# A change to a kernel

A Trainium2 kernel in raw Bass for eight cores. Each change is traced through the code before it is run; then its result is given, and at the end why.

## The inputs

From the reference program:

~~~python
kernel_name = 'mk_seq_preln_d1_jaxref_2048_b43df5'
~~~

The reference program's inputs, by name, type and shape, before any split over the cores:

~~~text
L0_attn_x: float32 [4, 4096, 2048]
L0_attn_Wq: float32 [2048, 2048]
L0_attn_bq: float32 [2048]
L0_attn_Wk: float32 [2048, 2048]
L0_attn_bk: float32 [2048]
L0_attn_Wv: float32 [2048, 2048]
L0_attn_bv: float32 [2048]
L0_attn_Wo: float32 [2048, 2048]
L0_attn_bo: float32 [2048]
L0_ffn_w_gate: float32 [8192, 2048]
L0_ffn_w_up: float32 [8192, 2048]
L0_ffn_w_down: float32 [2048, 8192]
~~~

## The kernel

This version passes the check below. Parts that the changes do not touch are left out, as marked.

~~~python
import numpy as np
from contextlib import ExitStack
import concourse.bass as bass
import concourse.mybir as mybir
from concourse.bass_utils import run_bass_kernel_spmd
F32 = mybir.dt.float32
BF16 = mybir.dt.bfloat16
FP8 = mybir.dt.float8e4
I32 = mybir.dt.int32
AF = mybir.ActivationFunctionType
ALU = mybir.AluOpType
AX = mybir.AxisListType
D = 2048
S = 4096
NH = 16
DH = 128
DF = 8192
OWN = 2048
NIC = D // 128
NTB = OWN // 128
NW = OWN // 512
NT = S // 128
# ... lines 23 to 35 left out
RND = float(3 * 2 ** 22)
# ... lines 37 to 39 left out
class Serial:
    def __init__(self, eng, sem):
        self.eng, self.sem, self.n = eng, sem, 0
    def step(self, inst):
        inst.then_inc(self.sem, 1)
        self.n += 1
        return inst
    def settle(self):
        if self.n:
            self.eng.wait_ge(self.sem, self.n)
def build():
    nc = bass.Bass("TRN2", target_bir_lowering=False)
    st = ExitStack()
    def din(name, shape):
        return nc.dram_tensor(name, shape, F32, kind="ExternalInput")
# ... lines 55 to 59 left out
    d_bias = din("bias", [128, 4 * NH])
    d_bvb = din("bvb", [128, D])
# ... lines 62 to 65 left out
    d_pos = din("pos", [128, 160])
    d_qpos = din("qpos", [128, 128])
    d_jcol = din("jcol", [128, 4])
    d_ident = din("ident", [128, 128])
    d_out = nc.dram_tensor("out", [OWN, D], F32, kind="ExternalOutput")
    d_qT = nc.dram_tensor("qTd", [NH, 128, OWN], BF16)
    d_kT = nc.dram_tensor("kTd", [NH, 128, S], BF16)
    d_v = nc.dram_tensor("vd", [S, D], BF16)
    d_x1 = nc.dram_tensor("x1d", [OWN, D], F32)
    d_h = nc.dram_tensor("hd", [NW, DF // 512, 128, 2048], F32)
    d_wdt = nc.dram_tensor("wdtd", [4, 8, 128, 4096], FP8)
    def sem(name):
        return st.enter_context(nc.semaphore(name))
# ... lines 79 to 82 left out
    ps = nc.alloc_psum_tensor("ps", [128, 4096], F32)
    pb = [ps[:, i * 512:(i + 1) * 512] for i in range(8)]
    g_identf = const("g_identf", 0, [128, 128], F32)
    g_identb = const("g_identb", 512, [128, 128], BF16)
    g_onesb = const("g_onesb", 768, [128, 128], BF16)
    g_ones128 = const("g_ones128", 1024, [128, 128], F32)
# ... lines 89 to 91 left out
    g_swn, g_inv, g_rnd, g_nrnd = g_mean[:, 0:3], g_mean[:, 3:6], g_mean[:, 6:7], g_mean[:, 7:8]
    g_rec127 = const("g_rec127", 1728, [128, 1], F32)
    g_jcol = const("g_jcol", 1760, [128, 4], F32)
    g_bias = const("g_bias", 1792, [128, 4 * NH], F32)
# ... lines 96 to 102 left out
    bvb = rest("bvb", 49152, [128, D], F32)
# ... lines 104 to 109 left out
    qposb = rest("qposb", 70400, [128, 128], F32)
    c_pos = rest("c_pos", 73728, [128, 160], F32)
# ... lines 112 to 130 left out
    m_c = sem("m_c")
    m_id = sem("m_id")
    m_bv = sem("m_bv")
    m_x = [sem("m_x0"), sem("m_x1")]
    m_wv = [sem(f"m_wv{c}") for c in range(4)]
# ... lines 136 to 195 left out
    def half(name, off, shape, dt):
# ... lines 197 to 253 left out
    HEADS = [(slice(0, FIRST), nrm[:, 0:2 * NH].rearrange("p (a h) -> p a h", a=2)[:, :, 0:FIRST]),
             (slice(FIRST, NH), nrm[:, 0:2 * NH].rearrange("p (a h) -> p a h", a=2)[:, :, FIRST:NH])]
# ... lines 256 to 267 left out
    with nc.Block() as block:
        @block.sync
        def _(Y):
            def head_load(h):
# ... lines 272 to 281 left out
                    Y.wait_ge(t_pv, PER * (h - 1))
                for part in range(4):
                    src = d_v.ap()[part * 1024:(part + 1) * 1024, h * 128:(h + 1) * 128]
                    Y.dma_start(vb[sl][:, part * 1024:(part + 1) * 1024].rearrange("p (kb d) -> p kb d", kb=8),
# ... lines 286 to 298 stand in the diff
            for u in range(NU):
                h, w, key = UNITS[u]
                Y.wait_ge(v_ro, u + 1)
                dst = (d_kT if key else d_qT).ap()[h, :, w * 512:(w + 1) * 512]
                Y.dma_start(dst, ro[u % 4][:]).then_inc(m_ro[u % 4], 16)
# ... lines 304 to 326 left out
            for b in range(NTB):
# ... lines 328 to 330 left out
                if b >= 2:
                    Y.dma_start(d_x1.ap()[(b - 2) * 128:(b - 1) * 128, :], x1b[b % 2][:]).then_inc(m_x1[b % 2], 16)
            for b in (NTB - 2, NTB - 1):
                Y.wait_ge(v_x1, 4 * (b + 1))
                Y.dma_start(d_x1.ap()[b * 128:(b + 1) * 128, :], x1b[b % 2][:]).then_inc(m_x1[b % 2], 16)
            for i in range(2):
                Y.wait_ge(m_x1[i], 16 * (NTB // 2))
        @block.gpsimd
        def _(G):
# ... lines 340 to 394 left out
        def _(T):
# ... lines 396 to 403 left out
            for kind, i, c in SEQ:
                if kind == "T":
# ... lines 406 to 409 left out
                    for ic in range(NIC):
                        tr = T.transpose(pb[ic // 8].bitcast(BF16)[:, (ic % 8) * 128:(ic % 8 + 1) * 128],
# ... lines 412 to 421 left out
                for ic in range(NIC):
                    at = ((i // 4) * NIC + ic) * 512 + (i % 4) * 128
                    mm = T.matmul(pb[2 + n % 6], xT[:, at:at + 128], wv[c][:, ic * 512:(ic + 1) * 512],
# ... lines 425 to 427 left out
            for u in range(NU):
# ... lines 429 to 438 left out
                for ic in range(NIC):
                    at = (w * NIC + ic) * 512
                    mm = T.matmul(pb[2 + u % 4], wh[g % 3][:, ic * 128:(ic + 1) * 128], xT[:, at:at + 512],
# ... lines 442 to 447 left out
            def score(i):
# ... lines 449 to 457 left out
                for other in range(2):
                    at = (16 * other + j) * 128
                    mm = T.matmul(pb[2 * (i % 2) + other][:, c0:512], kb[sl][:, at:at + 128],
                                  qb[sl][:, t * 512 + c0:(t + 1) * 512], start=True, stop=True)
                mm.then_inc(t_qk, 1)
            def value(i):
# ... lines 464 to 475 left out
                for other in range(2):
                    at = (16 * other + j) * 128
                    E = Eb[i % NE][:, 512 * other + c0:512 * (other + 1)]
                    T.matmul(pb[4 + b % 2][:, c0:512], vb[sl][:, at:at + 128], E, start=(j == 0 and other == 0),
                             stop=(last and other == 1))
                    mm = T.matmul(pb[6 + b % 2][:, c0:512], g_onesb[:], E, start=(j == 0 and other == 0),
                                  stop=(last and other == 1))
                mm.then_inc(t_pv, 1)
            def transposes(b):
# ... lines 485 to 488 left out
                for ic in range(NIC):
                    tr = T.transpose(pb[6 + ic // 8].bitcast(BF16)[:, (ic % 8) * 128:(ic % 8 + 1) * 128],
# ... lines 491 to 499 left out
            T.matmul(pb[0][:, 0:3], g_ones128[:], tot[:], start=True, stop=True).then_inc(t_tot, 1)
            T.wait_ge(v_ctx, 4 * NH)
            T.wait_ge(m_wo, 64)
            for b in range(NTB):
                for c in range(4):
# ... lines 505 to 509 left out
                    for h in range(NH):
                        at = ((b // 4) * NIC + h) * 512 + (b % 4) * 128
                        mm = T.matmul(pb[u % 6], ctxT[:, at:at + 128], Wo[:, h * D + c * 512:h * D + (c + 1) * 512],
                                      start=(h == 0), stop=(h == NH - 1))
                    mm.then_inc(t_o, 1)
                    if c == 0 and b >= 2:
                        transposes(b - 2)
            transposes(NTB - 2)
            transposes(NTB - 1)
        @block.scalar
        def _(A):
            own = Serial(A, a_own0)
            def bounds(part):
                cols, both = HEADS[part]
# ... lines 524 to 526 left out
                A.activation(nrm[:, 2 * NH:3 * NH][:, cols], nrm[:, 2 * NH:3 * NH][:, cols], AF.Exp, bias=0.0,
                             scale=0.5).then_inc(a_bnd, 1)
            def norm(i):
                A.wait_ge(v_stat, i + 1)
                own.step(A.activation(lnr[:, i:i + 1], lnr[:, i:i + 1], AF.Ln))
                own.settle()
                A.activation(lnr[:, i:i + 1], lnr[:, i:i + 1], AF.Exp, bias=0.0, scale=-0.5).then_inc(a_rstd, 1)
                A.wait_ge(v_shift, i + 1)
                if i >= 2:
                    A.wait_ge(t_tr, i - 1)
                A.activation(xn[i % 2][:], xb[i % 2][:], AF.Identity, bias=lnsh[:, i:i + 1],
                             scale=lnr[:, i:i + 1]).then_inc(a_norm, 1)
# ... lines 539 to 550 stand in the diff
            A.activation(r_S[:], c_w2[:], AF.Sin).then_inc(a_sin, 1)
            A.wait_ge(v_arg, 2)
            A.activation(r_C[:], c_w2[:], AF.Sin).then_inc(a_sin, 1)
            for u in range(NU):
                h, w, key = UNITS[u]
                at = (3 if key else 1) * NH + h
# ... lines 557 to 561 left out
                src = pb[2 + u % 4]
                A.activation(qs[u % 2][0:64, :], src[64:128, :], AF.Identity, bias=g_bias[0:64, at:at + 1])
                A.activation(qs[u % 2][64:128, :], src[0:64, :], AF.Identity, bias=g_bias[64:128, at:at + 1]).then_inc(a_sw, 1)
# ... lines 565 to 570 left out
            own = Serial(A, a_own3)
            def sums(b):
                A.wait_ge(v_x1, 4 * b + 4)
                own.settle()
                own.step(A.activation(dump[:], x1b[b % 2][:], AF.Identity, accum_out=sw[0][:, b:b + 1]))
                own.settle()
                A.activation(dump[:], x1b[b % 2][:], AF.Square, accum_out=sw[1][:, b:b + 1]).then_inc(a_sum, 1)
                A.wait_ge(a_sum, b + 1)
            def centre(b):
                A.wait_ge(v_var, b + 1)
                own.step(A.activation(sw[3][:, b:b + 1], sw[3][:, b:b + 1], AF.Ln))
                own.settle()
# ... lines 583 to 591 left out
            def evict(b):
                A.wait_ge(t_xi, b + 1)
                at = (b // 4) * NIC * 512
                dst = ctxT[:, at:at + 8 * 512].rearrange("p (c t) -> p c t", c=8)[:, :, (b % 4) * 128:(b % 4 + 1) * 128]
# ... lines 596 to 598 left out
            for i, (h, t, j) in enumerate(PAIRS):
# ... lines 600 to 603 left out
                src = ps[:, 1024 * (i % 2):1024 * (i % 2 + 1)]
# ... lines 605 to 615 left out
        def _(V):
# ... lines 617 to 629 left out
            def stats(i):
                e = i % 2
                V.wait_ge(m_x[e], 16 * (i // 2 + 1))
                own.settle()
                for s in range(4):
                    own.step(V.bn_stats(ln6[e][:, 6 * s:6 * s + 6], xb[e][:, s * 512:(s + 1) * 512]))
                own.settle()
                own.step(V.bn_aggr(lnmv[:, 2 * i:2 * i + 2], ln6[e][:]))
                own.settle()
                V.tensor_scalar(lnr[:, i:i + 1], lnmv[:, 2 * i + 1:2 * i + 2], 1e-5, None, ALU.add).then_inc(v_stat, 1)
            def shift(i):
                V.wait_ge(a_rstd, i + 1)
                V.scalar_tensor_tensor(lnsh[:, i:i + 1], lnmv[:, 2 * i:2 * i + 1], -1.0, lnr[:, i:i + 1], ALU.mult,
                                       ALU.mult).then_inc(v_shift, 1)
# ... lines 644 to 694 left out
            def table(b):
                o, at = b // 16, (b % 16) * 128
# ... lines 697 to 704 left out
            def chain(s):
                if s == 0:
                    freq()
                elif s < 5:
                    angle(s - 1, True, False)
                elif s == 5:
                    V.wait_ge(a_sin, 1)
                    angle(0, False, True)
                elif s < 9:
# ... lines 714 to 718 left out
            def value_out(n, c):
                V.wait_ge(t_v, n + 1)
                if n == 0:
                    V.wait_ge(m_bv, 16)
                if n >= 4:
                    V.wait_ge(m_vs[n % 4], 16 * (n // 4))
                V.tensor_tensor(vs[n % 4][:], pb[2 + n % 6], bvb[:, c * 512:(c + 1) * 512], ALU.add).then_inc(v_v, 1)
            def bounds(part):
                cols, both = HEADS[part]
                per_head = g_nmax[:].rearrange("p (h k) -> p h k", h=NH)[:, cols, :]
                nk, nq, half_log = nrm[:, 0:NH][:, cols], nrm[:, NH:2 * NH][:, cols], nrm[:, 2 * NH:3 * NH][:, cols]
                V.wait_ge(v_nm, LASTM[part])
                own.step(V.tensor_reduce(nk, per_head[:, :, 0:8], AX.X, ALU.max))
                own.settle()
                V.tensor_reduce(nq, per_head[:, :, 8:12], AX.X, ALU.max).then_inc(v_bnd, 1)
                V.wait_ge(a_bnd, 2 * part + 1)
                V.tensor_tensor(half_log, nk, nq, ALU.add).then_inc(v_bnd, 1)
                V.wait_ge(a_bnd, 2 * part + 2)
                V.tensor_scalar(g_negB[:, cols], half_log, -SCALE, None, ALU.mult).then_inc(v_negB, 1)
            def norm_max(u):
                V.wait_ge(t_nm, u + 1)
                V.tensor_reduce(g_nmax[:, column(u):column(u) + 1], pb[6 + u % 2], AX.X, ALU.max).then_inc(v_nm, 1)
            stats(0)
            shift(0)
# ... lines 743 to 755 stand in the diff
                    chain(n - 66)
                if 96 <= n < 112:
                    table(n - 80)
                n += 1
            for u in range(NU):
                h, w, key = UNITS[u]
                e, o, at = u % 2, w // 4, (w % 4) * 512
                V.wait_ge(a_sw, u + 1)
                bc = (2 if key else 0) * NH + h
                V.scalar_tensor_tensor(t1[e][:], pb[2 + u % 4], g_bias[:, bc:bc + 1], tabC[o][:, at:at + 512], ALU.add,
                                       ALU.mult).then_inc(v_t1, 1)
                V.tensor_tensor(qs[e][:], qs[e][:], tabS[o][:, at:at + 512], ALU.mult).then_inc(v_t2, 1)
# ... lines 768 to 776 left out
                V.tensor_tensor(ro[u % 4][:], t1[e][:], qs[e][:], ALU.add).then_inc(v_ro, 1)
# ... lines 778 to 781 left out
            own = Serial(V, v_own3)
            def mask(i):
                b, c0 = 4 * PAIRS[i][0] + PAIRS[i][1], first_col(i)
                V.wait_ge(a_exp, i + 1)
                E = columns(Eb[i % NE][:], c0, 128)
                V.tensor_tensor(E, E, g_masks[:].rearrange("p (a q) -> p a q", a=2), ALU.mult).then_inc(v_mask, 1)
            def invert(b, part):
# ... lines 789 to 791 left out
                sl = slice(256 * part, 256 * part + 256)
                V.reciprocal(rec[b % 2][:, sl], pb[6 + b % 2][:, sl]).then_inc(v_rec, 1)
            def context(b):
                at = ((b % 4) * NIC + b // 4) * 512
# ... lines 796 to 834 left out
            def evict(b):
                V.wait_ge(t_xi, b + 1)
                at = ((b // 4) * NIC + 8) * 512
                dst = ctxT[:, at:at + 8 * 512].rearrange("p (c t) -> p c t", c=8)[:, :, (b % 4) * 128:(b % 4 + 1) * 128]
# ... lines 839 to 885 left out
    NQ = 2 * (DF // 256)
    def place(name, off, shape, dt):
        return nc.alloc_sbuf_tensor_at(name, shape, dt, offset=XBASE + off)
    hacc = place("hacc", 199136, [128, OWN], F32)
    diag = [place(f"diag{i}", 207328 + 512 * i, [128, 128], F32) for i in range(2)]
    colg = place("colg", 208352, [128, NTB], F32)
    colu = place("colu", 208416, [128, NTB], F32)
    with nc.Block() as block:
# ... lines 894 to 899 left out
        sg = [place(f"sg{i}", 184320 + 2048 * i, [128, 512], F32) for i in range(3)]
        hb = [place(f"hb{i}", 190464 + 2048 * i, [128, 512], F32) for i in range(4)]
        m_wf = [sem(f"m_wf{i}") for i in range(3)]
        m_wds = [sem("m_wds0"), sem("m_wds1")]
        m_h = [sem(f"m_h{i}") for i in range(4)]
# ... lines 905 to 911 left out
        a_tern = sem("a_tern")
        v_cmb = sem("v_cmb")
        v_xs = sem("v_xs")
        t_m = sem("t_m")
        a_cp = sem("a_cp")
        v_s = sem("v_s")
        v_p = sem("v_p")
# ... lines 919 to 922 left out
        v_max = sem("v_max")
        PROD = [(5, "B11", "c"), (6, "B22", "d"), (4, "s1", "a"), (3, "s4", "c"), (0, "s3", "d"), (2, "s7", "c"),
                (1, "s6", "d")]
        COMB = [(5, 1, 3, ALU.add), (6, 0, 2, ALU.add), (4, 0, 3, ALU.add), (2, 2, 3, ALU.subtract),
# ... lines 927 to 929 left out
        def tokens(p, name):
            base = 2 * p * 8192
            at = {"B11": 0, "s4": 4096, "s3": 8192, "B22": 12288}
            if name in at:
                return ctxT[:, base + at[name]:base + at[name] + 4096]
            return xs[p][("s1", "s6", "s7").index(name)][:]
        def comb_index(q, m, k):
            return 2 * k + m if q == 0 else 10 * q + 5 * m + k
        def quad_jobs(i):
# ... lines 939 to 944 stand in the diff
            FIRSTJ.append(len(JOBS))
            JOBS += quad_jobs(i)
        NJOB = len(JOBS)
        def jobs_of(i):
            return list(range(FIRSTJ[i], FIRSTJ[i] + len(quad_jobs(i))))
        @block.gpsimd
        def _(G):
            G.memset(hacc[:], 0.0).then_inc(g_ones, 1)
        @block.sync
        def _(Y):
            def load(j):
                if j >= NJOB:
                    return
                m, q, k = JOBS[j]
                if j >= 3:
                    Y.wait_ge(a_tern, j - 2)
# ... lines 961 to 965 left out
            def done(j):
                m, ti, k = JOBS[j]
                if m == 2:
                    Y.wait_ge(a_tern, j + 1)
                    for c in range(4):
                        Y.dma_start(d_wdt.ap()[c, ti // 8, :, (ti % 8) * 512:(ti % 8 + 1) * 512],
                                    wdb[ti % 2][:, c * 512:(c + 1) * 512]).then_inc(m_wds[ti % 2], 16)
                load(j + 3)
            def store(i, n):
                f, w = 2 * (i // 2) + KIND[n][0], 2 * (i % 2) + KIND[n][1]
                if n < 2:
                    Y.wait_ge(v_p, 10 * i + 4 + 2 * n)
                else:
                    Y.wait_ge(v_h, 2 * i + n - 1)
                Y.dma_start(d_h.ap()[w, f // 4, :, (f % 4) * 512:(f % 4 + 1) * 512], hb[n][:]).then_inc(m_h[n], 16)
            for j in range(3):
# ... lines 982 to 991 stand in the diff
                store(i, 1)
                for j in jobs[2:3]:
                    done(j)
                store(i, 2)
            store(NQ - 1, 3)
            for n in range(4):
# ... lines 998 to 1003 stand in the diff
                return pb[4 + m] if name == "c" else pb[2 * m + i % 2] if name == "d" else pb[6 + m]
            def ready(i, b, m):
                q, p = i // 2, i % 2
                at = PROD[b][0]
                if p == 0:
                    for k in range(5):
                        if COMB[k][0] == at:
                            T.wait_ge(v_cmb, comb_index(q, m, k) + 1)
                if q == 0 and b >= 2:
                    T.wait_ge(v_xs, 5 * p + (0, 0, 1, 3, 5, 2, 4)[b])
                if b == 0:
                    if i >= 1:
                        T.wait_ge(v_p, 10 * (i - 1) + 7 + m)
                elif b == 1:
                    if i >= 2:
                        T.wait_ge(v_p, 10 * (i - 2) + 9 + m)
                elif b == 2:
                    if i >= 1:
                        T.wait_ge(v_p, 10 * (i - 1) + 1 + m)
                    else:
                        T.wait_ge(v_cg, NW)
                elif b in (3, 4):
                    if b == 3:
                        T.wait_ge(a_cp, 2 * i + 1 + m)
                    else:
# ... lines 1029 to 1034 stand in the diff
                        T.wait_ge(v_diag, b + 1)
                        T.matmul(pb[CGB[b // 4]][:, (b % 4) * 128:(b % 4 + 1) * 128], g_ones128[:], diag[b % 2][:],
                                 start=True, stop=True).then_inc(t_rows, 1)
                for b, (at, name, bk) in enumerate(PROD):
                    for m in range(2):
                        ready(i, b, m)
                        W, x = Wp[m][i // 2 % 2], tokens(i % 2, name)
                        for ic in range(8):
                            mm = T.matmul(bank(i, m, bk), W[:, 1024 * at + 128 * ic:1024 * at + 128 * (ic + 1)],
# ... lines 1044 to 1049 stand in the diff
                return pb[4 + m] if name == "c" else pb[2 * m + i % 2]
            def copy(i, m):
                A.wait_ge(t_m, 14 * i + m + 1)
                if i:
                    A.wait_ge(v_p, 10 * (i - 1) + 9 + m)
# ... lines 1055 to 1059 left out
            def ternary(j):
                m, q, k = JOBS[j]
                A.wait_ge(v_clip, j + 1)
                if m == 2:
                    if q >= 2:
                        A.wait_ge(m_wds[q % 2], 64 * (q // 2))
                    dst = wdb[q % 2][:]
                else:
                    if q >= 2:
                        A.wait_ge(t_m, 28 * (q - 1))
                    dst = Wp[m][q % 2][:, 2048 * k:2048 * (k + 1)]
                A.activation(dst, wfb[j % 3][:], AF.Identity, bias=g_nrnd, saturate=False).then_inc(a_tern, 1)
            def silu(i, n):
                o = 4 * i + n
                if n < 2:
                    A.wait_ge(v_p, 10 * i + (3 if n == 0 else 5))
# ... lines 1076 to 1078 left out
            def magnitude(i, n):
                o = 4 * i + n
                if n < 2:
                    A.wait_ge(v_p, 10 * i + 4 + 2 * n)
# ... lines 1083 to 1090 left out
            for i in range(NQ):
# ... lines 1092 to 1110 left out
                    rounding(j)
                magnitude(i, 1)
                silu(i, 2)
                for j in jobs[2:3]:
                    ternary(j)
# ... lines 1116 to 1121 stand in the diff
            def clip(j):
                V.wait_ge(a_rnd, j + 1)
                V.tensor_scalar(wfb[j % 3][:], wfb[j % 3][:], RND - 1.0, RND + 1.0, ALU.max, ALU.min).then_inc(v_clip, 1)
            def combine(q, m, k):
                dst, x, y, op = COMB[k]
                W = Wp[m][q % 2]
                to, one, two = [W[:, 1024 * n:1024 * n + 1024] for n in (dst, x, y)]
                n = comb_index(q, m, k)
                if k == 0:
                    V.wait_ge(a_tern, 1 + max(j for j in range(NJOB) if JOBS[j][:2] == (m, q)))
                    if q >= 2:
                        V.wait_ge(t_m, 28 * (q - 1))
# ... lines 1134 to 1136 left out
            def rest_sum(i, m):
                V.wait_ge(t_m, 14 * i + 3 + m)
                V.wait_ge(a_cp, 2 * i + 1 + m)
                V.tensor_tensor(Ta[m][:], bank(i, m, "d"), Ta[m][:], ALU.add).then_inc(v_s, 1)
            def token_sum(p, part):
                dst, x, y, op = [("s1", "B11", "B22", ALU.add), ("s7", "s4", "B22", ALU.add),
                                 ("s4", "s4", "B11", ALU.subtract), ("s6", "B11", "s3", ALU.add),
                                 ("s3", "s3", "B22", ALU.subtract)][part]
                if part in (2, 4):
                    V.wait_ge(v_xs, 5 * p + part)
                V.tensor_tensor(tokens(p, dst), tokens(p, x), tokens(p, y), op).then_inc(v_xs, 1)
            def bank(i, m, name):
                return pb[4 + m] if name == "c" else pb[2 * m + i % 2] if name == "d" else pb[6 + m]
            def left(i, m):
                V.wait_ge(t_m, 14 * i + 5 + m)
                V.wait_ge(v_s, 2 * i + m + 1)
                V.tensor_tensor(Ta[m][:], bank(i, m, "a"), Ta[m][:], ALU.subtract).then_inc(v_p, 1)
            def gate_out(i, n):
                o, w = 4 * i + n, 2 * (i % 2) + KIND[n][1]
                V.wait_ge(t_m, 14 * i + (7 if n == 0 else 9))
                if o >= 3:
                    V.wait_ge(v_max, o - 2)
                V.tensor_tensor(sg[o % 3][:], bank(i, 0, "cd"[n]), Cg[:, w * 512:(w + 1) * 512],
                                ALU.mult).then_inc(v_p, 1)
            def up_out(i, n):
                o = 4 * i + n
                V.wait_ge(t_m, 14 * i + (8 if n == 0 else 10))
                V.wait_ge(a_silu, o + 1)
                if i:
                    V.wait_ge(m_h[n], 16 * i)
                    V.wait_ge(a_abs, 4 * (i - 1) + n + 1)
                V.tensor_tensor(hb[n][:], bank(i, 1, "cd"[n]), sg[o % 3][:], ALU.mult).then_inc(v_p, 1)
            def last_out(i, n, m):
                o = 4 * i + n
                V.wait_ge(t_m, 14 * i + (11 if n == 2 else 13) + m)
                V.wait_ge(v_p, 10 * i + 1 + m)
                if m == 0:
                    if o >= 3:
                        V.wait_ge(v_max, o - 2)
                    dst = sg[o % 3][:]
                else:
                    if i:
                        V.wait_ge(m_h[n], 16 * i)
                        V.wait_ge(a_abs, 4 * (i - 1) + n + 1)
                    dst = hb[n][:]
                V.tensor_tensor(dst, bank(i, m, "cd"[n - 2]), Ta[m][:], ALU.add).then_inc(v_p, 1)
            def gate_scale(i, n):
                o, w = 4 * i + n, 2 * (i % 2) + KIND[n][1]
                V.wait_ge(v_p, 10 * i + (7 if n == 2 else 9))
                V.tensor_tensor(sg[o % 3][:], sg[o % 3][:], Cg[:, w * 512:(w + 1) * 512], ALU.mult).then_inc(v_tg, 1)
            def product(i, n):
                o = 4 * i + n
                V.wait_ge(a_silu, o + 1)
                V.wait_ge(v_p, 10 * i + (8 if n == 2 else 10))
                V.tensor_tensor(hb[n][:], hb[n][:], sg[o % 3][:], ALU.mult).then_inc(v_h, 1)
            def row_max(i, n):
                o, w = 4 * i + n, 2 * (i % 2) + KIND[n][1]
                V.wait_ge(a_abs, o + 1)
                if o:
                    V.wait_ge(v_max, o)
                else:
# ... lines 1198 to 1203 stand in the diff
            for b in range(NTB):
                if b >= 2:
                    V.wait_ge(t_rows, b - 1)
                V.tensor_scalar(diag[b % 2][:], g_identf[:], colg[:, b:b + 1], None, ALU.mult).then_inc(v_diag, 1)
            V.wait_ge(t_rows, NTB)
            for w in range(NW):
                V.tensor_copy(Cg[:, w * 512:(w + 1) * 512], pb[CGB[w]]).then_inc(v_cg, 1)
            V.wait_ge(v_cg, NW)
# ... lines 1212 to 1217 left out
            for i in range(NQ):
                jobs, q = jobs_of(i), i // 2 + 1
                more = q < NQ // 2
# ... lines 1221 to 1230 left out
                rest_sum(i, 1)
                for j in jobs[0:1]:
                    clip(j)
                left(i, 0)
# ... lines 1235 to 1240 stand in the diff
                gate_out(i, 0)
                if more and i % 2:
                    combine(q, 1, 0)
                up_out(i, 0)
# ... lines 1245 to 1259 left out
                row_max(i, 1)
                last_out(i, 2, 1)
                if more and i % 2:
                    combine(q, 1, 4)
# ... lines 1264 to 1426 stand in the diff
                        V.wait_ge(t_out, 3 * grp + tb + 1)
                    else:
                        V.wait_ge(t_wl, 8 * (grp + 1))
                    V.wait_ge(m_xo[tb], 16 * (grp + 1))
                    if grp:
                        V.wait_ge(m_o[tb], 16 * grp)
                    V.scalar_tensor_tensor(outb[tb][:], pb[base + tb], cd[:, w * 4 + tb:w * 4 + tb + 1], x1in[tb][:],
                                           ALU.mult, ALU.add).then_inc(v_out, 1)
    st.close()
    return nc
def own_index(par):
    return np.concatenate([np.arange(128 * (2 * i + par), 128 * (2 * i + par) + 128) for i in range(NTB)])
def host_inputs(inputs):
# ... lines 1440 to 1452 left out
        own = vec(name).reshape(NH, 128)[:, perm].T
        return [own, np.roll(own, 64, axis=0)]
    row = np.arange(128, dtype=np.float32)
    freq = np.tile(np.arange(64, dtype=np.float32), 2)
    sign = np.repeat(np.array([-1.0, 1.0], np.float32), 64)
    shared = dict(
# ... lines 1459 to 1461 left out
        bvb=np.ascontiguousarray(np.broadcast_to(vec("L0_attn_bv"), (128, D))),
        bob=np.ascontiguousarray(np.broadcast_to(vec("L0_attn_bo"), (128, D))),
# ... lines 1464 to 1485 left out
~~~

## The check

Each version is built for the chip and then run in the instruction-level simulator with its race detector on. The run must end, and the outputs must be finite and agree with the reference within bounds. A version can fail by a data race, a semaphore race, a deadlock, NaN or inf, wrong values, a read of memory that it has not written, or a refusal by the build. The simulator fills memory that was never written with NaN and refuses most reads of bytes that still belong to an earlier tile.

## Change 1, to the kernel above

~~~diff
--- before.py
+++ after.py
@@ -286,13 +286,14 @@
                                 src.rearrange("(kb p) d -> p kb d", p=128)).then_inc(m_v[sl], 16)
             Y.dma_start(xb[0][:], d_xkv.ap()[0:128, :]).then_inc(m_x[0], 16)
             Y.dma_start(xb[1][:], d_xkv.ap()[128:256, :]).then_inc(m_x[1], 16)
-            Y.wait_ge(m_wv[0], 64)
-            Y.dma_start(bvb[:], d_bvb.ap()).then_inc(m_bv, 16)
-            for dst, src in [(g_jcol, d_jcol), (g_bias, d_bias), (c_pos, d_pos), (g_identf, d_ident), (qposb, d_qpos)]:
-                Y.dma_start(dst[:], src.ap()).then_inc(m_c, 16)
             for i in range(2, NT):
                 Y.wait_ge(a_norm, i - 1)
                 Y.dma_start(xb[i % 2][:], d_xkv.ap()[i * 128:(i + 1) * 128, :]).then_inc(m_x[i % 2], 16)
+                if i == 2:
+                    Y.dma_start(bvb[:], d_bvb.ap()).then_inc(m_bv, 16)
+                if i == 12:
+                    for dst, src in [(g_jcol, d_jcol), (g_bias, d_bias), (c_pos, d_pos), (g_identf, d_ident), (qposb, d_qpos)]:
+                        Y.dma_start(dst[:], src.ap()).then_inc(m_c, 16)
             Y.wait_ge(t_v, NVU)
             for k in range(2):
                 Y.dma_start(wa_t[k][:], wa_src(k)).then_inc(m_wa[k], 16)
@@ -539,12 +540,12 @@
             norm(0)
             for kind, i, c in SEQ:
                 if kind == "T":
-                    if i + 1 < NT:
-                        norm(i + 1)
                     A.wait_ge(t_tr, i + 1)
                     at = (i // 4) * NIC * 512
                     dst = xT[:, at:at + 8 * 512].rearrange("p (c t) -> p c t", c=8)[:, :, (i % 4) * 128:(i % 4 + 1) * 128]
                     A.activation(dst, pb[0].bitcast(BF16).rearrange("p (c t) -> p c t", c=8), AF.Identity).then_inc(a_tev, 1)
+                    if i + 1 < NT:
+                        norm(i + 1)
             A.wait_ge(m_c, 16 * 5)
             A.activation(r_f[:, 0:1], g_jcol[:, 0:1], AF.Exp, bias=0.0, scale=FREQ).then_inc(a_f, 1)
             A.wait_ge(v_arg, 1)
@@ -743,13 +744,16 @@
             n = 0
             for kind, i, c in SEQ:
                 if kind == "T":
-                    if i + 1 < NT:
+                    if 0 < i < NT - 1:
                         stats(i + 1)
-                        shift(i + 1)
                     V.wait_ge(t_tr, i + 1)
                     at = ((i // 4) * NIC + 8) * 512
                     dst = xT[:, at:at + 8 * 512].rearrange("p (c t) -> p c t", c=8)[:, :, (i % 4) * 128:(i % 4 + 1) * 128]
                     V.tensor_copy(dst, pb[1].bitcast(BF16).rearrange("p (c t) -> p c t", c=8)).then_inc(v_tev, 1)
+                    if i == 0:
+                        stats(1)
+                    if i + 1 < NT:
+                        shift(i + 1)
                     continue
                 value_out(n, c)
                 if 66 <= n < 66 + 25:
@@ -939,6 +943,33 @@
             q = i // 2 + 1
             first = [(0, q, 0), (0, q, 1), (1, q, 0)] if i % 2 == 0 else [(1, q, 1)]
             return (first if q < NQ // 2 else []) + ([(2, i - 1, 0), (2, i, 0)] if i % 2 else [])
+        hq = [place(f"hq{i}", 129024 * i, [128, 64 * 512], BF16) for i in range(2)]
+        hst = [place(f"hst{i}", (65536, 73728, 90112)[i], [128, 2048], F32) for i in range(3)]
+        wds = [place(f"wds{i}", 114688 + 4096 * i, [128, 8 * 512], FP8) for i in range(3)]
+        x1in = [place(f"x1i{i}", 98304 + 2048 * i, [128, 512], F32) for i in range(4)]
+        outb = [place(f"ob{i}", 106496 + 2048 * i, [128, 512], F32) for i in range(4)]
+        Fb = place("Fb", 81920, [128, OWN], F32)
+        hm = place("hm", 208480, [128, NTB], F32)
+        ha = place("ha", 208544, [128, NTB], F32)
+        hf = place("hf", 208608, [128, NTB], F32)
+        cd = place("cd", 208672, [128, NTB], F32)
+        dgd = diag + [place(f"dgd{i}", 126976 + 512 * i, [128, 128], F32) for i in range(4)]
+        t_hmax = sem("t_hmax")
+        v_hf = sem("v_hf")
+        v_dgd = sem("v_dgd")
+        t_fb = sem("t_fb")
+        v_fb = sem("v_fb")
+        m_hl = [sem(f"m_hl{i}") for i in range(3)]
+        v_scale = sem("v_scale")
+        v_hq = sem("v_hq")
+        m_wl = [sem(f"m_wl{i}") for i in range(3)]
+        t_wl = sem("t_wl")
+        t_out = sem("t_out")
+        m_xo = [sem(f"m_xo{i}") for i in range(4)]
+        v_out = sem("v_outd")
+        m_o = [sem(f"m_o{i}") for i in range(4)]
+        QG = [(w, g) for w in range(NW) for g in range(16)]
+        WL = [(w, c, k) for w in range(NW) for c in range(4) for k in range(8)]
         JOBS = [(0, 0, 0), (0, 0, 1), (1, 0, 0), (1, 0, 1)]
         FIRSTJ = []
         for i in range(NQ):
@@ -982,10 +1013,35 @@
                 load(j)
             for j in range(4):
                 done(j)
+            def load_h(k):
+                if k < len(QG):
+                    if k >= 3:
+                        Y.wait_ge(v_hq, k - 2)
+                    w, g = QG[k]
+                    Y.dma_start(hst[k % 3][:], d_h.ap()[w, g]).then_inc(m_hl[k % 3], 16)
+            def load_w(k):
+                if k < len(WL):
+                    if k >= 3:
+                        Y.wait_ge(t_wl, k - 2)
+                    w, c, kk = WL[k]
+                    Y.dma_start(wds[k % 3][:], d_wdt.ap()[c, kk]).then_inc(m_wl[k % 3], 16)
+            def first_loads():
+                Y.wait_ge(t_m, 14 * (NQ - 1))
+                Y.wait_ge(v_xs, 10)
+                for n in range(4):
+                    Y.wait_ge(m_h[n], 16 * 12)
+                for n in range(2):
+                    Y.wait_ge(m_wds[n], 64 * 12)
+                for k in range(2):
+                    load_h(k)
+                for k in range(3):
+                    load_w(k)
             for i in range(NQ):
                 jobs = jobs_of(i)
                 if i:
                     store(i - 1, 3)
+                if i == NQ - 1:
+                    first_loads()
                 for j in jobs[0:2]:
                     done(j)
                 store(i, 0)
@@ -998,6 +1054,23 @@
                 Y.wait_ge(m_h[n], 16 * NQ)
             for i in range(2):
                 Y.wait_ge(m_wds[i], 16 * 4 * 32)
+            Y.wait_ge(t_m, 14 * NQ)
+            for k in range(2, 17):
+                load_h(k)
+                if k % 2 and k >= 5:
+                    load_w((k + 1) // 2)
+            load_w(9)
+            load_h(17)
+            load_h(18)
+            load_w(10)
+            load_h(19)
+            for grp in range(1, 16):
+                for k in range(8):
+                    load_w(8 * grp + k + 3)
+                    if k % 2 == 1:
+                        load_h(16 + 4 * grp + k // 2)
+            for i in range(4):
+                Y.wait_ge(m_o[i], 16 * 16)
         @block.tensor
         def _(T):
             def bank(i, m, name):
@@ -1029,6 +1102,20 @@
                         T.wait_ge(v_s, 2 * i + 1 + m)
                 else:
                     T.wait_ge(v_p, 10 * i + (3 if b == 5 else 5) + m)
+            def maxima(half, banks):
+                T.wait_ge(v_max, 4 * (NQ - 1 + half))
+                if half == 0:
+                    T.wait_ge(v_p, 10 * (NQ - 1))
+                for x in range(2):
+                    for b in range(4):
+                        at = ((2 * half + x) * 4 + b) * 128
+                        tr = T.transpose(pb[banks[x]][:, b * 128:(b + 1) * 128], hacc[:, at:at + 128], g_identf[:])
+                    tr.then_inc(t_hmax, 1)
+            def row(first, dst):
+                for b in range(4):
+                    T.wait_ge(v_dgd, first + b + 1)
+                    T.matmul(dst[:, b * 128:(b + 1) * 128], g_ones128[:], dgd[(first + b) % 6][:], start=True,
+                             stop=True).then_inc(t_fb, 1)
             for i in range(NQ):
                 if i == 0:
                     for b in range(NTB):
@@ -1044,6 +1131,42 @@
                                           x[:, 512 * ic:512 * (ic + 1)], start=(b < 3 and ic == 0), stop=(ic == 7),
                                           skip_group_check=(b >= 3))
                         mm.then_inc(t_m, 1)
+                    if i == NQ - 1 and b == 2:
+                        maxima(0, (0, 2))
+                    if i == NQ - 1 and b in (4, 5):
+                        row(4 * (b - 4), pb[2 * (b - 4)])
+            for grp in range(16):
+                w, c = grp // 4, grp % 4
+                base = ((grp + 1) % 2) * 4
+                if grp == 0:
+                    T.wait_ge(v_p, 10 * NQ - 2)
+                elif grp == 1:
+                    T.wait_ge(v_p, 10 * NQ)
+                    T.wait_ge(v_fb, 2)
+                else:
+                    T.wait_ge(v_out, 4 * (grp - 1))
+                if grp == 2:
+                    T.wait_ge(v_fb, 4)
+                for k in range(8):
+                    n = 8 * grp + k
+                    T.wait_ge(m_wl[n % 3], 16 * (n // 3 + 1))
+                    for c8 in range(8):
+                        f = k * 8 + c8
+                        if c == 0 and f % 4 == 0:
+                            T.wait_ge(v_hq, 16 * w + f // 4 + 1)
+                        for tb in range(4):
+                            mm = T.matmul(pb[base + tb], hq[w % 2][:, f * 512 + tb * 128:f * 512 + (tb + 1) * 128],
+                                          wds[n % 3][:, c8 * 512:(c8 + 1) * 512], start=(f == 0), stop=(f == 63))
+                            if k == 7 and c8 == 7 and tb < 3:
+                                mm.then_inc(t_out, 1)
+                    mm.then_inc(t_wl, 1)
+                    if grp == 1 and k == 3:
+                        T.wait_ge(v_out, 4)
+                        maxima(1, (4, 5))
+                    if grp == 1 and k == 5:
+                        row(8, pb[6])
+                    if grp == 1 and k == 6:
+                        row(12, pb[7])
         @block.scalar
         def _(A):
             def bank(i, m, name):
@@ -1116,6 +1239,23 @@
             silu(NQ - 1, 3)
             magnitude(NQ - 1, 2)
             magnitude(NQ - 1, 3)
+            def load_x(grp):
+                w, c = grp // 4, grp % 4
+                for tb in range(4):
+                    if grp:
+                        A.wait_ge(v_out, 4 * (grp - 1) + tb + 1)
+                    row = (w * 4 + tb) * 128
+                    A.dma_start(x1in[tb][:], d_x1.ap()[row:row + 128, c * 512:(c + 1) * 512]).then_inc(m_xo[tb], 16)
+            A.wait_ge(t_m, 14 * NQ)
+            load_x(0)
+            for grp in range(16):
+                w, c = grp // 4, grp % 4
+                for tb in range(4):
+                    A.wait_ge(v_out, 4 * grp + tb + 1)
+                    row = (w * 4 + tb) * 128
+                    A.dma_start(d_out.ap()[row:row + 128, c * 512:(c + 1) * 512], outb[tb][:]).then_inc(m_o[tb], 16)
+                if grp + 1 < 16:
+                    load_x(grp + 1)
         @block.vector
         def _(V):
             own = Serial(V, v_own4)
@@ -1198,6 +1338,44 @@
                     V.wait_ge(g_ones, 1)
                 ha = hacc[:, w * 512:(w + 1) * 512]
                 V.tensor_tensor(ha, ha, sg[o % 3][:], ALU.max).then_inc(v_max, 1)
+            def scales(half, banks):
+                cols = slice(8 * half, 8 * half + 8)
+                for x in range(2):
+                    V.wait_ge(t_hmax, 2 * half + x + 1)
+                    at = 8 * half + 4 * x
+                    own.step(V.tensor_reduce(hm[:, at:at + 4], pb[banks[x]].rearrange("p (b k) -> p b k", b=4), AX.X,
+                                             ALU.max))
+                own.settle()
+                own.step(V.tensor_tensor(ha[:, cols], hm[:, cols], colu[:, cols], ALU.mult))
+                own.settle()
+                own.step(V.tensor_scalar(ha[:, cols], ha[:, cols], 1e-5, None, ALU.max))
+                own.settle()
+                own.step(V.reciprocal(hf[:, cols], ha[:, cols]))
+                own.settle()
+                own.step(V.tensor_tensor(hf[:, cols], hf[:, cols], colu[:, cols], ALU.mult))
+                own.settle()
+                own.step(V.tensor_scalar(cd[:, cols], ha[:, cols], g_rec127[:], g_swn[:, 2:3], ALU.mult, ALU.mult))
+                V.tensor_scalar(hf[:, cols], hf[:, cols], 127.0, None, ALU.mult).then_inc(v_hf, 1)
+                V.wait_ge(v_hf, half + 1)
+            def diagonal(b):
+                if b >= 6:
+                    V.wait_ge(t_fb, b - 5)
+                V.tensor_scalar(dgd[b % 6][:], g_identf[:], hf[:, b:b + 1], None, ALU.mult).then_inc(v_dgd, 1)
+            def factors(w, src):
+                V.wait_ge(t_fb, 4 * w + 4)
+                V.tensor_copy(Fb[:, w * 512:(w + 1) * 512], src).then_inc(v_fb, 1)
+            def quantise(k):
+                w, g = QG[k]
+                V.wait_ge(m_hl[k % 3], 16 * (k // 3 + 1))
+                V.wait_ge(v_fb, w + 1)
+                hv = hst[k % 3][:].rearrange("p (a t) -> p a t", a=4)
+                fb = Fb[:, w * 512:(w + 1) * 512].unsqueeze(1).broadcast_to([128, 4, 512])
+                V.tensor_tensor(hv, hv, fb, ALU.mult).then_inc(v_scale, 1)
+                V.wait_ge(v_scale, k + 1)
+                if w >= 2 and g == 0:
+                    V.wait_ge(t_wl, 32 * (w - 1))
+                V.tensor_scalar(hq[w % 2][:, g * 2048:(g + 1) * 2048], hst[k % 3][:], RND, -RND, ALU.add,
+                                ALU.add).then_inc(v_hq, 1)
             own.step(V.tensor_scalar(colg[:], g_sxinv[:], g_swn[:, 0:1], None, ALU.mult))
             own.step(V.tensor_scalar(colu[:], g_sxinv[:], g_swn[:, 1:2], None, ALU.mult))
             own.settle()
@@ -1235,6 +1413,10 @@
                 for j in jobs[1:2]:
                     clip(j)
                 left(i, 1)
+                if i == NQ - 1:
+                    scales(0, (0, 2))
+                    for b in range(6):
+                        diagonal(b)
                 if i == 0:
                     token_sum(1, 0)
                     token_sum(1, 1)
@@ -1264,163 +1446,42 @@
                 if i == 0:
                     token_sum(1, 3)
                     token_sum(1, 4)
+                if i == NQ - 1:
+                    diagonal(6)
+                    diagonal(7)
+                    factors(0, pb[0])
+                    quantise(0)
                 product(i, 2)
                 last_out(i, 3, 0)
                 gate_scale(i, 3)
                 last_out(i, 3, 1)
+                if i == NQ - 1:
+                    factors(1, pb[2])
+                    quantise(1)
                 if more and i % 2 == 0:
                     combine(q, 0, 0)
                     combine(q, 0, 1)
             product(NQ - 1, 3)
             row_max(NQ - 1, 2)
             row_max(NQ - 1, 3)
-    with nc.Block() as block:
-        hq = [place(f"hq{i}", 0 + 65536 * i, [128, 64 * 512], BF16) for i in range(2)]
-        hst = [place(f"hst{i}", 131072 + 8192 * i, [128, 2048], F32) for i in range(3)]
-        wds = [place(f"wds{i}", 155648 + 4096 * i, [128, 8 * 512], FP8) for i in range(3)]
-        x1in = [place(f"x1i{i}", 167936 + 2048 * i, [128, 512], F32) for i in range(4)]
-        outb = [place(f"ob{i}", 176128 + 2048 * i, [128, 512], F32) for i in range(4)]
-        Fb = place("Fb", 184320, [128, OWN], F32)
-        hm = place("hm", 208480, [128, NTB], F32)
-        ha = place("ha", 208544, [128, NTB], F32)
-        hf = place("hf", 208608, [128, NTB], F32)
-        cd = place("cd", 208672, [128, NTB], F32)
-        t_hmax = sem("t_hmax")
-        v_own5 = sem("v_own5")
-        v_hf = sem("v_hf")
-        v_dgd = sem("v_dgd")
-        t_fb = sem("t_fb")
-        v_fb = sem("v_fb")
-        m_hl = [sem(f"m_hl{i}") for i in range(3)]
-        v_scale = sem("v_scale")
-        v_hq = sem("v_hq")
-        m_wl = [sem(f"m_wl{i}") for i in range(3)]
-        t_wl = sem("t_wl")
-        t_out = sem("t_out")
-        m_xo = [sem(f"m_xo{i}") for i in range(4)]
-        v_out = sem("v_outd")
-        m_o = [sem(f"m_o{i}") for i in range(4)]
-        QG = [(w, g) for w in range(NW) for g in range(16)]
-        WL = [(w, c, k) for w in range(NW) for c in range(4) for k in range(8)]
-        @block.sync
-        def _(Y):
-            def load_h(k):
-                if k < len(QG):
-                    if k >= 3:
-                        Y.wait_ge(v_hq, k - 2)
-                    w, g = QG[k]
-                    Y.dma_start(hst[k % 3][:], d_h.ap()[w, g]).then_inc(m_hl[k % 3], 16)
-            def load_w(k):
-                if k < len(WL):
-                    if k >= 3:
-                        Y.wait_ge(t_wl, k - 2)
-                    w, c, kk = WL[k]
-                    Y.dma_start(wds[k % 3][:], d_wdt.ap()[c, kk]).then_inc(m_wl[k % 3], 16)
-            for k in range(3):
-                load_h(k)
-                load_w(k)
-            for k in range(3, 16):
-                load_h(k)
-            for grp in range(16):
-                for k in range(8):
-                    load_w(8 * grp + k + 3)
-                    if k % 2 == 1:
-                        load_h(16 + 4 * grp + k // 2)
-            for i in range(4):
-                Y.wait_ge(m_o[i], 16 * 16)
-        @block.tensor
-        def _(T):
-            for w in range(NW):
-                for b in range(4):
-                    at = (w * 4 + b) * 128
-                    tr = T.transpose(pb[w][:, b * 128:(b + 1) * 128], hacc[:, at:at + 128], g_identf[:])
-                tr.then_inc(t_hmax, 1)
-            for b in range(NTB):
-                T.wait_ge(v_dgd, b + 1)
-                T.matmul(pb[4 + b // 4][:, (b % 4) * 128:(b % 4 + 1) * 128], g_ones128[:], diag[b % 2][:], start=True,
-                         stop=True).then_inc(t_fb, 1)
-            T.wait_ge(v_fb, NW)
+            V.wait_ge(t_m, 14 * NQ)
+            for k in range(2, 16):
+                quantise(k)
+            V.wait_ge(a_tern, NJOB)
+            for n in range(4):
+                V.wait_ge(m_h[n], 16 * NQ)
+            for n in range(2):
+                V.wait_ge(m_wds[n], 64 * 32)
             for grp in range(16):
                 w, c = grp // 4, grp % 4
-                base = (grp % 2) * 4
-                if grp >= 2:
-                    T.wait_ge(v_out, 4 * (grp - 1))
-                for k in range(8):
-                    n = 8 * grp + k
-                    T.wait_ge(m_wl[n % 3], 16 * (n // 3 + 1))
-                    for c8 in range(8):
-                        f = k * 8 + c8
-                        if c == 0 and f % 4 == 0:
-                            T.wait_ge(v_hq, 16 * w + f // 4 + 1)
-                        for tb in range(4):
-                            mm = T.matmul(pb[base + tb], hq[w % 2][:, f * 512 + tb * 128:f * 512 + (tb + 1) * 128],
-                                          wds[n % 3][:, c8 * 512:(c8 + 1) * 512], start=(f == 0), stop=(f == 63))
-                            if k == 7 and c8 == 7 and tb < 3:
-                                mm.then_inc(t_out, 1)
-                    mm.then_inc(t_wl, 1)
-        @block.scalar
-        def _(A):
-            def load_x(grp):
-                w, c = grp // 4, grp % 4
-                for tb in range(4):
-                    if grp:
-                        A.wait_ge(v_out, 4 * (grp - 1) + tb + 1)
-                    row = (w * 4 + tb) * 128
-                    A.dma_start(x1in[tb][:], d_x1.ap()[row:row + 128, c * 512:(c + 1) * 512]).then_inc(m_xo[tb], 16)
-            load_x(0)
-            for grp in range(16):
-                w, c = grp // 4, grp % 4
-                for tb in range(4):
-                    A.wait_ge(v_out, 4 * grp + tb + 1)
-                    row = (w * 4 + tb) * 128
-                    A.dma_start(d_out.ap()[row:row + 128, c * 512:(c + 1) * 512], outb[tb][:]).then_inc(m_o[tb], 16)
-                if grp + 1 < 16:
-                    load_x(grp + 1)
-        @block.vector
-        def _(V):
-            own = Serial(V, v_own5)
-            def quantise(k):
-                w, g = QG[k]
-                V.wait_ge(m_hl[k % 3], 16 * (k // 3 + 1))
-                hv = hst[k % 3][:].rearrange("p (a t) -> p a t", a=4)
-                fb = Fb[:, w * 512:(w + 1) * 512].unsqueeze(1).broadcast_to([128, 4, 512])
-                V.tensor_tensor(hv, hv, fb, ALU.mult).then_inc(v_scale, 1)
-                V.wait_ge(v_scale, k + 1)
-                if w >= 2 and g == 0:
-                    V.wait_ge(t_wl, 32 * (w - 1))
-                V.tensor_scalar(hq[w % 2][:, g * 2048:(g + 1) * 2048], hst[k % 3][:], RND, -RND, ALU.add,
-                                ALU.add).then_inc(v_hq, 1)
-            for w in range(NW):
-                V.wait_ge(t_hmax, w + 1)
-                own.step(V.tensor_reduce(hm[:, w * 4:(w + 1) * 4], pb[w].rearrange("p (b k) -> p b k", b=4), AX.X,
-                                         ALU.max))
-            own.settle()
-            own.step(V.tensor_tensor(ha[:], hm[:], colu[:], ALU.mult))
-            own.settle()
-            own.step(V.tensor_scalar(ha[:], ha[:], 1e-5, None, ALU.max))
-            own.settle()
-            own.step(V.reciprocal(hf[:], ha[:]))
-            own.settle()
-            own.step(V.tensor_tensor(hf[:], hf[:], colu[:], ALU.mult))
-            own.settle()
-            own.step(V.tensor_scalar(cd[:], ha[:], g_rec127[:], g_swn[:, 2:3], ALU.mult, ALU.mult))
-            V.tensor_scalar(hf[:], hf[:], 127.0, None, ALU.mult).then_inc(v_hf, 1)
-            V.wait_ge(v_hf, 1)
-            for b in range(NTB):
-                if b >= 2:
-                    V.wait_ge(t_fb, b - 1)
-                V.tensor_scalar(diag[b % 2][:], g_identf[:], hf[:, b:b + 1], None, ALU.mult).then_inc(v_dgd, 1)
-            V.wait_ge(t_fb, NTB)
-            for w in range(NW):
-                V.tensor_copy(Fb[:, w * 512:(w + 1) * 512], pb[4 + w]).then_inc(v_fb, 1)
-            V.wait_ge(v_fb, NW)
-            own.settle()
-            for k in range(16):
-                quantise(k)
-            for grp in range(16):
-                w, c = grp // 4, grp % 4
-                base = (grp % 2) * 4
+                base = ((grp + 1) % 2) * 4
                 for k in range(16 + 4 * grp, min(20 + 4 * grp, len(QG))):
+                    if k == 22:
+                        scales(1, (4, 5))
+                        for b in range(8, 16):
+                            diagonal(b)
+                        for x in range(2):
+                            factors(2 + x, pb[6 + x])
                     quantise(k)
                 for tb in range(4):
                     if tb < 3:
~~~

### Trace

1. Hunks in order.
 - Sync, first block: drops `Y.wait_ge(m_wv[0], 64)`; `bvb` is loaded at i=2 and the five `m_c` loads at i=12.
 - Scalar, first block: `norm(i + 1)` moves after the `pb[0]` eviction.
 - Vector, first block: `stats(i + 1)` stays early for 0<i<31, `stats(1)` moves after eviction 0, `shift` moves after eviction.
 - Allocations: `hq`, `hst`, `wds`, `x1in`, `outb`, `Fb` and their semaphores move into the MLP block, all but `hq[0]` at new offsets; `dgd` is new.
 - Sync: `first_loads` at i=63 and a down-projection tail.
 - Tensor: `maxima`, `row`, and the down matmuls with bank bases swapped.
 - Scalar: the output queue moves into this block.
 - Vector: `scales`, `diagonal`, `factors`, `quantise` are partly inside quad 63; the old last block goes.

2. First-block order. For i=0, Vector runs stats(0), shift(0), waits `t_tr` 1, evicts, runs stats(1), then shift(1) waits `a_rstd` 2. Scalar evicts on `t_tr` 1, then norm(1) waits `v_stat` 2. No circle. Middle, i=15: stats(16) needs `m_x[0]`, whose load waits `a_norm` 15, meaning norms 0 to 14; norm(14) ran after eviction 13. Last: i=30 gives stats(31); i=31 gives none. The count is 32 in index order. `xb` is refilled only after `a_norm`, which follows stats through `v_stat`.

3. Does the later `bvb` or `m_c` load starve a waiter? `value_out` at n=0 waits `m_bv` 16, and that load needs only `a_norm` 1. `m_c` needs `a_norm` 11; its printed waiter, Scalar, comes after the SEQ loop. The GpSimd lines are left out. Nothing printed closes a circle.

4. Space map at the new offsets: hq0 0–65536, hst0/1 65536–81920, Fb 81920–90112, hst2 90112–98304, x1in –106496, outb –114688, wds –126976, dgd[2..5] –129024, hq1 129024–194560. hq1 covers `sg` (184320) and `hb[0]`, `hb[1]`, stopping at 194560, where `hb[2]` starts. New tiles do not overlap each other. The offsets of `xs`, `Wp` and `wfb` are left out; only hst0/1, Fb, wds, dgd and the first 8192 bytes of hq0 are written before quad 63 ends.

5. Are those early writes behind their last readers? `first_loads` waits `t_m` 14*63=882, so Tensor's products of quads 0–62 are finished. Vector's writes follow `left(63, 1)`, which needs `t_m` 888. `quantise(0)` and `quantise(1)` write hq0 bytes 0–8192; quad 63 has p=1, whose `ctxT` tokens start at element 16384. Parity-0 `Wp` is idle, since q=31 is odd. The printed lines are consistent with every early tile lying on dead data.

6. Early DRAM reads. `load_h(0)`, `load_h(1)` read d_h[0,0] and [0,1], f 0–7, so i up to 7; `m_h` 16*12 covers i up to 11. `load_w(0..2)` reads kk 0–2, so ti 0–23, twelve per parity: `m_wds` 64*12 is exact. Can later increments satisfy these waits early? Vector waits `m_h[n]` 16*i before rewriting `hb[n]`, and `ternary` waits `m_wds` 64*(q//2), so increments are serial per slot. The Trainium skill warns about DMAs in flight sharing a semaphore; here full totals are awaited.

7. PSUM in quad 63. Bank "d" is pb[1], pb[3]; pb[0], pb[2] were quad 62's. `maxima(0, (0, 2))` waits `v_p` 630, so quad 62's reads are over, and `v_max` 252, so `hacc` columns for w=0,1 are final; quad 63 updates w=2,3. Must row_max(62,3) precede `scales(0)` on Vector? Its call is in left-out lines; the tail `product`, `row_max`, `row_max` mirrors it. `gate_out(63, 1)` requires `v_max` 4*63-1 and `last_out(63,2,0)` 4*63, so a later placement is conceivable. Unseen; not counted as a fault.

8. Chain in quad 63. Six diagonals follow `scales(0)` without a `t_fb` wait. After b=4, `row(0, pb[0])` has `v_dgd` 1–4; Vector has already reduced pb[0]. After b=5, `row(4, pb[2])` needs `v_dgd` 5–8. Diagonals 6, 7 come after `last_out(63,2,1)`, which needs `t_m` 14*63+12, reached at b=5. They wait `t_fb` 1 and 2. `factors(0)` needs `t_fb` 4; `factors(1)` needs 8 and stands after `last_out(63,3,1)`, by which time b=6 has run. It turns without a circle. `quantise(0)` waits for hst0, which Sync issued before any wait on quad 63's stores.

9. Down banks. Group 0 uses pb[4..7] after `v_p` 638: `last_out(63,2,*)` has read "c" and `left` has read "a". Group 1 uses pb[0..3] after `v_p` 640 and `v_fb` 2. In group 1, `maxima(1, (4, 5))` waits `v_out` 4, so group 0 is drained; rows 8–15 go to pb[6], pb[7]. Group 2 waits `v_fb` 4, which follows both reductions and copies. Vector's `base` uses the same swapped formula.

10. Vector group 1: quantise 20, 21, then at k=22 scales(1), diagonals 8–15. Diagonal 14 waits `t_fb` 9, given by `row(8)` after k=5. Can Tensor get there? n=13 loads on `t_wl` 11, n=14 on `t_wl` 12 after load_h(20), which needs `v_hq` 18. All are available. `row(12)` needs diagonals through 15, which wait `t_fb` 10. `load_h(21)` needs `t_wl` 12, reached before `maxima(1)`.

11. Sync tail: `load_w(3)` at k=5 needs `t_wl` 1, and so `v_hq` 2; `load_w(10)` needs `t_wl` 8 and so `v_hq` 16; `load_h(19)` needs `v_hq` 17, and quantise(16) precedes group 0's eviction. Loads cover 0–127 and 0–63 once each.

12. hq1 writes begin at quantise(16), after `a_tern` NJOB, all `m_h`, `m_wds` and `t_m` 14*64. `row_max(63,3)` awaited `a_abs`, so Scalar is done with `hb` and `sg`. `x1in` and `outb` come after `t_m` 896.

13. The dropped `own.settle()` before reading `cd`: `v_hf` rides the next Vector instruction and is awaited, followed by `v_scale` waits. The Trainium skill calls VectorE strict FIFO, so a later completion covers `cd`. `ha` in `row_max` is local and shadows nothing in `scales`.

14. Weighing: no fault was found in printed lines. The riskiest new access is the early `wds`, `hst` and `dgd` write over the running MLP, closed by `t_m` 14*(NQ-1), subject to unseen offsets and the unseen row_max(62,3) position. The forecast is a pass.

Verdict before the run: it passes the check (chance of passing: 77 in 100).

### Result

The version passed the check. It also gave the right result on a Trainium2 chip.

## Why change 1 passed

A near version deadlocked:

~~~text
DeadlockException: Deadlock detected!
simulate(): machine quiescent with 5 timeline(s) still parked — deadlock:
  Core 0: DVE waits for SP, SP waits for PE, PE waits for DVE.
  Core 0: DVE is stuck at I-46735 (EventSemaphore, just before kernel.py:1373): m_hl2 (Sem224) is 112 and must be >= 128. SP I-25514 (DMACopy, kernel.py:1021) would add 16, but comes 5 instructions after I-25509, where SP is stuck; 13 more instructions would add to it.
[cut]
~~~

From that version to this one:

~~~diff
--- before.py
+++ after.py
@@ -1477,11 +1477,11 @@
                 base = ((grp + 1) % 2) * 4
                 for k in range(16 + 4 * grp, min(20 + 4 * grp, len(QG))):
+                    if k == 22:
+                        scales(1, (4, 5))
+                        for b in range(8, 16):
+                            diagonal(b)
+                        for x in range(2):
+                            factors(2 + x, pb[6 + x])
                     quantise(k)
-                if grp == 1:
-                    scales(1, (4, 5))
-                    for b in range(8, 16):
-                        diagonal(b)
-                    for x in range(2):
-                        factors(2 + x, pb[6 + x])
                 for tb in range(4):
                     if tb < 3:
~~~

The weakest place is the second half of the scales, inside down group 1. Tensor does `row(8, pb[6])` after k == 5 (n = 13, `t_wl` 14), where it waits for `v_dgd` 9, made by Vector's `diagonal(8)`. Vector must reach `scales(1, (4, 5))` using only loads that Sync can issue by then.

`if k == 22:` keeps this right. Before it come only `quantise(20)` and `quantise(21)`; `load_h(20)` stands behind `t_wl` 10 and `load_h(21)` behind `t_wl` 12, both reached before `maxima(1, (4, 5))`.

The near version called the scales after the whole loop, so after `quantise(23)`. Its message fits: `m_hl2` needs 128, the eighth load of slot 2, k = 23, and has 112, seven loads. Five instructions before that DMACopy is the wait of `load_w(17)` for `t_wl` 15, given after n = 14. Sync is past `load_w(16)`, so `t_wl` is at least 14, and the only wait of Tensor on Vector between that and n = 14 is in `row(8, pb[6])`. The message says that PE waits for DVE but, as printed, not where; the count supplies it.

The deciding rule shows in the message, where the DMACopy that Vector needs comes after the instruction at which SP is stuck: each queue issues in order, so a wait must not stand ahead of its own supplier in the ring.

The trace in hindsight. The forecast was right. Step 10 decided it: it counted "load_h(21) needs `t_wl` 12" and placed the scales at k=22, before any load behind `t_wl` 15.

One false step. Step 4: "only hst0/1, Fb, wds, dgd and the first 8192 bytes of hq0 are written before quad 63 ends"; `scales(0, (0, 2))` also writes `hm`, `ha`, `hf` and `cd`. These lie at 208480 to 208736, directly after `colu`, so the verdict stands.

Steps 3, 5 and 7 rested partly on left-out lines: the GpSimd waits, the offsets of `xs`, `Wp` and `wfb`, and the position of `row_max(62, 3)`. The pass, and the right result on the chip, settle that none of these broke the run.

To carry over. When work that one engine awaits is interleaved into another engine's streaming loop, count which loads the streaming engine needs before that work, and check that the queue issuing them is not itself held by progress that the waiting engine makes only after that wait.
